# A change to a kernel

A Trainium2 kernel in raw Bass. Each change is traced through the code before it is run; then its result is given, and at the end why.

## The inputs

From the reference program:

~~~python
kernel_name = 'mk_macaron_d1_jaxref_r8_966d9e'
~~~

The reference program's inputs, by name, type and shape:

~~~text
L0_attn_hidden_states: float32 [16, 256, 128]
L0_attn_Wq: float32 [128, 128]
L0_attn_Wk: float32 [128, 128]
L0_attn_Wv: float32 [128, 128]
L0_attn_Wb: float32 [128, 4]
L0_attn_conv_q_w: float32 [128, 4]
L0_attn_conv_k_w: float32 [128, 4]
L0_attn_conv_v_w: float32 [128, 4]
L0_attn_ms_w3: float32 [128, 3]
L0_attn_ms_w15: float32 [128, 15]
L0_attn_ms_w31: float32 [128, 31]
L0_attn_kernel_mix_w: float32 [96, 32]
L0_attn_channel_mixer_w: float32 [128, 128]
L0_attn_fusion_w1: float32 [140, 256]
L0_attn_fusion_b1: float32 [256]
L0_attn_fusion_w2: float32 [256, 12]
L0_attn_fusion_b2: float32 [12]
L0_attn_o_norm_w: float32 [32]
L0_attn_Wo: float32 [128, 128]
L0_ffn_gate_w: float32 [8, 128]
L0_ffn_wi_gate: float32 [8, 512, 128]
L0_ffn_wi_up: float32 [8, 512, 128]
L0_ffn_wo: float32 [8, 128, 512]
~~~

## The kernel

This version passes the check below. Parts that the changes do not touch are left out, as marked.

~~~python
from contextlib import ExitStack
import numpy as np
import concourse.bass as bass
from concourse import mybir
F32 = mybir.dt.float32
F32R = mybir.dt.float32r
BF16 = mybir.dt.bfloat16
U32 = mybir.dt.uint32
ALU = mybir.AluOpType
ACT = mybir.ActivationFunctionType
AX = mybir.AxisListType
P = 128
BATCH, SEQ, D = 16, 256, 128
H, DH = 4, 32
CHUNK = 32
NT = BATCH * SEQ // P
TPP = 4
NPAIR = NT // TPP
PT = TPP * P
NCH = SEQ // CHUNK
QC = P // CHUNK
E, TOPK, F = 8, 2, 512
CAP = int(BATCH * SEQ / E * 1.25)
SLOTS = E * CAP
CT = CAP // P
HALF = CAP // 2
FT = F // P
TAPS = 4
PAD = TAPS - 1
LAGS = 31
MS = SEQ // P * LAGS
GRP = 8
YB = NT + 2 * TPP
NGRP = NT // GRP
NOUT = 3 * H
LN_EPS, L2_EPS, RMS_EPS = 1e-5, 1e-6, 1e-5
C_ID, C_HEAD, C_UP, C_ONE = 0, 128, 256, 384
C_NEG, C_INC, C_IOTA = 512, 544, 576
C_END = C_IOTA + E
def shape_constants():
    c = np.zeros((P, C_END), np.float32)
    p = np.arange(P)
    c[:, C_ID:C_ID + P] = np.eye(P)
    c[:, C_HEAD:C_HEAD + P] = p[:, None] // DH == p[None, :] // DH
    c[:, C_UP:C_UP + P] = p[:, None] < p[None, :]
    c[:, C_ONE:C_ONE + P] = 1.0
    e = np.arange(CHUNK)
    c[:, C_NEG:C_NEG + CHUNK] = -1.0 * (e[None, :] < p[:, None] % CHUNK)
    c[:, C_INC:C_INC + CHUNK] = p[:, None] % CHUNK <= e[None, :]
    c[:, C_IOTA:C_IOTA + E] = np.arange(E)
    return c
def bc(ap, shape):
    return ap.to_broadcast(list(shape))
class Memory:
    def __init__(self, nc, ctx):
        self.nc, self.ctx = nc, ctx
    def sb(self, name, shape, dt=F32):
        return self.ctx.enter_context(self.nc.sbuf_tensor(name, list(shape), dt))
    def ps(self, name, shape, dt=F32):
        return self.ctx.enter_context(self.nc.psum_tensor(name, list(shape), dt))
    def sem(self, name):
        return self.ctx.enter_context(self.nc.semaphore(name))
class Raw:
    def __init__(self, m):
        self.wqkv = m.sb("wqkv", [P, 3, D])
        self.taps = m.sb("taps", [P, TAPS, 3 * D])
        self.ms3, self.ms15, self.ms31 = m.sb("ms3", [P, 3]), m.sb("ms15", [P, 15]), m.sb("ms31", [P, 31])
        self.mixT = m.sb("mixT", [P, 3 * D])
        self.chan = m.sb("chan", [P, D])
        self.base = m.sb("base", [P, 3, D])
        self.wo, self.onorm = m.sb("wo_raw", [P, D]), m.sb("onorm", [P, 1])
    def loads(self, io, k):
        return [
            (self.wqkv[:], io.wqkv), (self.taps[:].rearrange("p a b -> p (a b)"), io.taps.partition_broadcast(P)),
            (self.ms3[:], io.ms3), (self.ms15[:], io.ms15), (self.ms31[:], io.ms31), (self.chan[:], io.chan),
            (self.wo[:], io.wo), (k.wb[:], io.wb), (k.w1[:], io.w1[0:D, :]), (k.w1s[:], io.w1[D:D + NOUT, :]),
            (k.b1[:], io.b1), (k.w2[:], io.w2.rearrange("(f p) n -> p f n", p=P)),
            (k.b2[:], io.b2.partition_broadcast(P)),
        ] + [(self.onorm[DH * h:DH * h + DH, :], io.onorm.rearrange("(d a) -> d a", a=1)) for h in range(H)] \
          + [(self.mixT[DH * h:DH * h + DH, 3 * DH * h:3 * DH * h + 3 * DH], io.mixT) for h in range(H)]
    def mix(self, pe, bank):
        for i in range(3):
            mm = pe.matmul(bank[:, i * D:i * D + D], self.mixT[:, i * D:i * D + D], self.chan[:], start=True, stop=True)
        return mm
    def fold(self, dve, k, part, folded):
        lag = lambda n: k.lag[:, n, :]
        if part == 0:
            for tap in range(TAPS):
                dve.tensor_tensor(k.wtap[:, tap, :], self.taps[:, tap, :],
                                  self.wqkv[:].rearrange("p a b -> p (a b)"), ALU.mult)
            dve.tensor_scalar(k.wout[:], self.wo[:], self.onorm[:, 0:1], None, ALU.mult)
            dve.wait_ge(folded, 1)
        if part < 2:
            for n in range(8) if part == 0 else range(8, LAGS):
                dve.tensor_scalar(lag(n), self.base[:, 2, :], self.ms31[:, 30 - n:31 - n], None,
                                  ALU.mult).then_inc(folded, 1)
        if part == 2:
            dve.wait_ge(folded, 1 + LAGS)
            for n in range(15):
                dve.scalar_tensor_tensor(lag(n), self.base[:, 1, :], self.ms15[:, 14 - n:15 - n], lag(n),
                                         ALU.mult, ALU.add).then_inc(folded, 1)
        if part == 3:
            dve.wait_ge(folded, 1 + LAGS + 15)
            for n in range(3):
                dve.scalar_tensor_tensor(lag(n), self.base[:, 0, :], self.ms3[:, 2 - n:3 - n], lag(n),
                                         ALU.mult, ALU.add)
class Steps:
    def __init__(self, eng, sem, base=0):
        self.eng, self.sem, self.base, self.n = eng, sem, base, 0
    def done(self, ins):
        self.n += 1
        ins.then_inc(self.sem, 1)
        self.eng.wait_ge(self.sem, self.base + self.n)
def wait_apart(eng, sem, value, beat):
    eng.wait_ge(sem, value)
    eng.sem_inc(beat, 1)
def layernorm_stats(dve, link, stat, mv, tiles, varied, beat):
    for j, tile in enumerate(tiles):
        last = dve.bn_stats(stat[:, j, :], tile)
    link(last)
    dve.sem_inc(beat, 1)
    for j in range(len(tiles)):
        last = dve.bn_aggr(mv[:, j, :], stat[:, j, :])
    last.then_inc(varied, 1)
def scatter(pool, k, io, j, c, sent):
    pool.indirect_dma_start(io.queue[c], bass.IndirectOffsetOnAxis(ap=k.slot[:, j, c:c + 1], axis=0),
                            k.xn[:, j, :], None, bounds_check=SLOTS - 1, oob_is_err=False).then_inc(sent, 16)
def gather(pool, io, c, slot, dst, got):
    pool.indirect_dma_start(dst, None, io.rows[c], bass.IndirectOffsetOnAxis(ap=slot, axis=0)).then_inc(got, 16)
def route(nc, io, keep, name, raw=None):
    k = keep
    with ExitStack() as ctx:
        m = Memory(nc, ctx)
        sem = lambda s: m.sem(f"{name}_{s}")
        sb = lambda s, shape, dt=F32: m.sb(f"{name}_{s}", shape, dt)
        stat, mv = sb("stat", [P, GRP, 6]), sb("mv", [P, GRP, 2])
        std, rstd = sb("std", [P, GRP]), sb("rstd", [P, GRP])
        xn = k.xn
        xnT = sb("xnT", [P, GRP * P])
        logit = sb("logit", [P, GRP, E])
        top, index = sb("top", [P, GRP, 8]), sb("index", [P, GRP, 8], U32)
        idx = sb("idx", [P, GRP, TOPK])
        hot = sb("hot", [P, GRP, TOPK, E], BF16)
        seen = [sb(f"seen{i}", [P, 1, TOPK * E], BF16) for i in range(2)]
        more = sb("more", [P, TOPK * E])
        prod, pos = sb("prod", [P, GRP * TOPK, E]), sb("pos", [P, GRP, TOPK])
        place, valid = sb("place", [P, GRP, TOPK]), sb("valid", [P, GRP, TOPK])
        gap, ratio, share = sb("gap", [P, GRP]), sb("ratio", [P, GRP]), sb("share", [P, GRP, TOPK])
        ptr = m.ps(f"{name}_ptr", [P, 2, 512])
        plog, ppos = m.ps(f"{name}_plog", [P, 512]), m.ps(f"{name}_ppos", [P, 512])
        chain, beat = sem("chain"), sem("beat")
# ... lines 152 to 155 left out
        CLEARS = 3
        if raw:
            zero = sb("zero", [P, SLOTS // P // 2 * D])
            xgot, cleared = [sem(f"xgot{i}") for i in range(2)], sem("cleared")
            cgot, wiped = sem("cgot"), sem("wiped")
        def clear(sp, c, done):
            queue = io.queue[c].rearrange("(p r) d -> p (r d)", p=P)
            half = SLOTS // P // 2 * D
            for n in range(2):
                sp.dma_start(queue[:, n * half:(n + 1) * half], zero[:]).then_inc(done, 16)
            sp.dma_start(io.rows[c][SLOTS:SLOTS + 1, :], zero[0:1, 0:D]).then_inc(done, 16)
        block = ctx.enter_context(nc.Block())
        @block.sync
        def _(sp):
            if raw:
                x = io.x.rearrange("(n p) d -> p n d", p=P)
                sp.dma_start(k.x[:, 0:GRP, :], x[:, 0:GRP, :]).then_inc(xgot[0], 16)
                sp.dma_start(k.const[:], io.const).then_inc(cgot, 16)
                sp.dma_start(k.gate[:], io.gate).then_inc(cgot, 16)
                sp.dma_start(k.x[:, GRP:NT, :], x[:, GRP:NT, :]).then_inc(xgot[1], 16)
                sp.wait_ge(wiped, 2)
                clear(sp, 0, cleared)
            for e in range(2):
                load_expert(sp, io, k.w[e], e, later)
            if raw:
                loads = raw.loads(io, k)
                for dst, src in loads:
                    sp.dma_start(dst, src).then_inc(later, 16)
                clear(sp, 1, later)
            sp.wait_ge(later, 16 * (2 + (len(loads) + CLEARS if raw else 0)))
        @block.vector
        def _(dve):
            steps = Steps(dve, chain)
            link = steps.done
            dve.memset(seen[0][:], 0.0)
            link(dve.memset(k.count[:], 0.0))
            def statistics(g):
                if raw and g < 2:
                    dve.wait_ge(xgot[g], 16)
                layernorm_stats(dve, link, stat, mv, [k.x[:, g * GRP + j, :] for j in range(GRP)], varied, beat)
            def normalise(g):
                dve.wait_ge(rooted, g + 1)
                link(dve.reciprocal(rstd[:], std[:]))
                for j in range(GRP):
                    last = dve.tensor_scalar(xn[:, g * GRP + j, :], k.x[:, g * GRP + j, :],
                                             mv[:, j, 0:1], rstd[:, j:j + 1], ALU.subtract, ALU.mult)
                last.then_inc(normed, 1)
            if raw:
                for i, eps in enumerate((LN_EPS, L2_EPS, RMS_EPS)):
                    dve.memset(k.eps[:, i:i + 1], eps)
                dve.memset(k.slot[:], 0)
            statistics(0)
            normalise(0)
            if raw:
                dve.wait_ge(cgot, 32)
                dve.tensor_copy(k.upper[:], k.const[:, C_UP:C_UP + P])
                dve.tensor_copy(k.ones[:], k.const[:, C_ONE:C_ONE + P])
            for g in range(NGRP):
# ... lines 214 to 229 left out
                if g + 1 < NGRP:
                    normalise(g + 1)
                    link(dve.tensor_reduce(more[:], hot[:].rearrange("p a b c -> p (b c) a"), AX.X, ALU.add))
                    link(dve.tensor_tensor(k.count[:], k.count[:], more[:], ALU.add))
                    link(dve.tensor_copy(seen[(g + 1) % 2][:, 0, :], k.count[:]))
                dve.wait_ge(placed, g + 1)
                link(dve.tensor_tensor(prod[:], ppos[:, 0:GRP * TOPK * E].rearrange("p (a b) -> p a b", b=E),
                                       hot[:].rearrange("p a b c -> p (a b) c"), ALU.mult))
                link(dve.tensor_reduce(pos[:].rearrange("p a b -> p (a b)"), prod[:], AX.X, ALU.add))
                dve.tensor_scalar(valid[:], pos[:], float(CAP), None, ALU.is_lt)
                link(dve.scalar_tensor_tensor(place[:], idx[:], float(CAP), pos[:], ALU.mult, ALU.add))
                link(dve.scalar_tensor_tensor(place[:], place[:], -float(SLOTS), valid[:], ALU.add, ALU.mult))
                dve.tensor_scalar(k.slot[:, g * GRP:(g + 1) * GRP, :], place[:], float(SLOTS), None,
                                  ALU.add).then_inc(slotted, 1)
                dve.wait_ge(powered, g + 1)
                link(dve.tensor_scalar(gap[:], ratio[:], 1.0, None, ALU.add))
                link(dve.reciprocal(share[:, :, 0], gap[:]))
                link(dve.tensor_tensor(share[:, :, 1], share[:, :, 0], ratio[:], ALU.mult))
                link(dve.scalar_tensor_tensor(k.share[:, g * GRP:(g + 1) * GRP, :], share[:], 0.5, valid[:],
                                              ALU.mult, ALU.mult))
        @block.scalar
        def _(act):
            def root(g):
                act.wait_ge(varied, g + 1)
                act.activation(std[:], mv[:, :, 1], ACT.Sqrt, bias=k.eps[:, 0:1]).then_inc(rooted, 1)
            root(0)
            for g in range(NGRP):
                for n in range(2):
                    act.wait_ge(turned, g * 2 + n + 1)
                    act.activation(xnT[:, n * 512:n * 512 + 512], ptr[:, n, :], ACT.Copy).then_inc(evac, 1)
                if g + 1 < NGRP:
                    root(g + 1)
                act.wait_ge(gapped, g + 1)
                act.activation(ratio[:], gap[:], ACT.Exp).then_inc(powered, 1)
        @block.tensor
        def _(pe):
            if raw:
                pe.wait_ge(cgot, 32)
            for g in range(NGRP):
                pe.wait_ge(normed, g + 1)
                for n in range(2):
                    for j in range(4):
                        mm = pe.transpose(ptr[:, n, j * P:j * P + P], xn[:, g * GRP + n * 4 + j, :],
                                          k.const[:, C_ID:C_ID + P])
                    mm.then_inc(turned, 1)
                pe.wait_ge(evac, 2 * g + 2)
                for j in range(GRP):
                    mm = pe.matmul(plog[:, j * E:j * E + E], xnT[:, j * P:j * P + P], k.gate[:], start=True, stop=True)
                mm.then_inc(scored, 1)
                pe.wait_ge(counted, g + 1)
                flat = hot[:].rearrange("p a b c -> p a (b c)")
                pe.matmul(ppos[:, 0:GRP * TOPK * E], k.upper[:], flat, start=True, stop=False)
                for j in range(GRP - 1):
                    pe.matmul(ppos[:, (j + 1) * TOPK * E:GRP * TOPK * E], k.ones[:],
                              bc(flat[:, j:j + 1, :], [P, GRP - 1 - j, TOPK * E]), start=False, stop=False)
                pe.matmul(ppos[:, 0:GRP * TOPK * E], k.ones[:], bc(seen[g % 2][:], [P, GRP, TOPK * E]),
                          start=False, stop=True).then_inc(placed, 1)
        @block.gpsimd
        def _(pool):
            if raw:
                pool.memset(zero[:], 0.0).then_inc(wiped, 1)
                pool.memset(raw.mixT[:], 0.0).then_inc(wiped, 1)
                pool.wait_ge(cleared, 16 * CLEARS)
            for g in range(NGRP):
                pool.wait_ge(slotted, g + 1)
                for j in range(g * GRP, (g + 1) * GRP):
                    scatter(pool, k, io, j, 0, sent)
            pool.wait_ge(sent, 16 * NT)
def load_expert(sp, io, w, e, got):
    sp.dma_start(w[:].rearrange("p a b -> p (a b)"), io.wexp[bass.ds(e * P, P), :]).then_inc(got, 16)
def experts(nc, io, keep, name, raw=None):
    k = keep
    with ExitStack() as ctx:
# ... lines 303 to 327 left out
        NQ = TOPK * E
        NB = 2 * FT
        SPLIT_AT = (4, 6)
        @block.sync
        def _(sp):
            for par in range(2):
                sp.sem_inc(wgot[par], 16)
            def load(c, e, par, weights=True):
                q = c * E + e
                wait_apart(sp, turned, q + 1, beat)
                sp.dma_start(xs[par][:], io.queue[c][bass.ds(e * CAP, CAP), :].rearrange(
                    "(s p) d -> p s d", p=P)).then_inc(xgot[par], 16)
                if weights:
                    wait_apart(sp, wfree, q - 1, beat)
                    load_expert(sp, io, w[par], e, wgot[par])
            def store(c, e, par):
                q = c * E + e
                wait_apart(sp, rready, 2 * q + 4, beat)
                sp.dma_start(io.rows[c][bass.ds(e * CAP, CAP), :].rearrange("(s p) d -> p s d", p=P),
                             rows[par][:]).then_inc(stored[c][par], 16)
            for c in range(TOPK):
                if c:
                    sp.wait_ge(sent, 16 * NT)
                for e in range(2):
                    load(c, e, e, weights=(c > 0))
                    if c:
                        store(c - 1, E - 2 + e, e)
                with sp.Fori(1, E // 2) as ee:
                    for par in range(2):
                        load(c, ee * 2 + par, par)
                        store(c, ee * 2 + par - 2, par)
            for e in range(2):
                store(TOPK - 1, E - 2 + e, e)
            for par in range(2):
                sp.wait_ge(stored[TOPK - 1][par], 16 * E // 2)
        @block.tensor
        def _(pe):
            pe.sem_inc(turned, 2)
            def turn(q, par, half):
                pe.wait_ge(xgot[par], 16 * half)
                for s in range(CT):
                    mm = pe.transpose(pt[:, s // 4, (s % 4) * P:(s % 4) * P + P], xs[par][:, s, :],
                                      k.const[:, C_ID:C_ID + P])
                mm.then_inc(turned, 1)
            def down(par, s):
                for f in range(FT):
                    mm = pe.matmul(po[:, s // 4, (s % 4) * P:(s % 4) * P + P], hid[par][:, f, s * P:s * P + P],
                                   w[par][:, 2, f * P:f * P + P], start=(f == 0), stop=(f == FT - 1))
                return mm
            def queue(q, par, half, follow):
                pe.wait_ge(evac, 2 * q + 2)
                pe.wait_ge(split, 4 * q + 4)
                for c in range(2):
                    for f in range(FT):
                        n = c * FT + f
                        pe.wait_ge(hfree, q * NB + n + 1)
                        cols = slice(c * HALF, c * HALF + HALF)
                        fs = slice(f * P, f * P + P)
                        for i, bank in enumerate((pg, pu)):
                            out = bank[n % 2][:, 0:HALF]
                            pe.matmul(out, whi[par][:, i, fs], xlo[par][:, cols], start=True, stop=False)
                            pe.matmul(out, wlo[par][:, i, fs], xhi[par][:, cols], start=False, stop=False)
                            pe.matmul(out, whi[par][:, i, fs], xhi[par][:, cols], start=False,
                                      stop=True).then_inc(gued, 1)
                if follow is not None:
                    turn(q + 1, 1 - par, follow)
                pe.wait_ge(rready, 2 * q + 2)
                pe.wait_ge(hfree, q * NB + FT + 2)
                for s in range(HALF // P):
                    down(par, s)
                pe.wait_ge(hfree, q * NB + NB + 2)
                for s in range(HALF // P, CT):
                    mm = down(par, s)
                mm.then_inc(downed, 1)
            turn(0, 0, 1)
            if raw:
                raw.mix(pe, pg[0]).then_inc(based, 1)
                pe.wait_ge(folded, 1)
            with pe.Fori(0, NQ // 2 - 1) as r:
                queue(r * 2, 0, r + 1, r + 1)
                queue(r * 2 + 1, 1, r + 1, r + 2)
            queue(NQ - 2, 0, NQ // 2, NQ // 2)
            queue(NQ - 1, 1, NQ // 2, None)
        @block.scalar
        def _(act):
            def evacuate(q, par):
                act.wait_ge(turned, q + 3)
                act.activation(xhi[par][:, 0:512], pt[:, 0, :], ACT.Copy).then_inc(evac, 1)
                act.activation(xhi[par][:, 512:CAP], pt[:, 1, 0:CAP - 512], ACT.Copy).then_inc(evac, 1)
            def high(par, half, i):
                act.wait_ge(wgot[par], 16 * half)
                act.activation(whi[par][:, i, :], w[par][:, i, :], ACT.Copy).then_inc(rounded, 1)
            def queue(q, par, follow):
                for n in range(NB):
                    act.wait_ge(gued, 2 * (q * NB + n) + 1)
                    act.activation(sg[n % 2][:], pg[n % 2][:, 0:HALF], ACT.Silu).then_inc(silued, 1)
                    if follow is not None and n in SPLIT_AT:
                        high(1 - par, follow, SPLIT_AT.index(n))
                if follow is not None:
                    evacuate(q + 1, 1 - par)
            high(0, 1, 0)
            high(0, 1, 1)
            evacuate(0, 0)
            with act.Fori(0, NQ // 2 - 1) as r:
                queue(r * 2, 0, r + 1)
                queue(r * 2 + 1, 1, r + 2)
            queue(NQ - 2, 0, NQ // 2)
            queue(NQ - 1, 1, None)
        @block.vector
        def _(dve):
            dve.sem_inc(hfree, 2)
            dve.sem_inc(rready, 2)
            def low_weights(q, par, i):
                dve.wait_ge(rounded, 2 * q + i + 1)
                dve.tensor_tensor(wlo[par][:, i, :], w[par][:, i, :], whi[par][:, i, :], ALU.subtract).then_inc(split, 1)
            def low_rows(q, par):
                dve.wait_ge(evac, 2 * q + 1)
                dve.tensor_tensor(xlo[par][:, 0:512], pt[:, 0, :], xhi[par][:, 0:512], ALU.subtract).then_inc(split, 1)
                dve.wait_ge(evac, 2 * q + 2)
                dve.tensor_tensor(xlo[par][:, 512:CAP], pt[:, 1, 0:CAP - 512], xhi[par][:, 512:CAP],
                                  ALU.subtract).then_inc(split, 1)
            def queue(q, par, follow=True):
                for n in range(NB):
                    c, f = n // FT, n % FT
                    dve.wait_ge(silued, q * NB + n + 1)
                    dve.wait_ge(gued, 2 * (q * NB + n) + 2)
                    dve.tensor_tensor(hid[par][:, f, c * HALF:c * HALF + HALF], sg[n % 2][:],
                                      pu[n % 2][:, 0:HALF], ALU.mult).then_inc(hfree, 1)
                    if follow and n in SPLIT_AT:
                        low_weights(q + 1, 1 - par, SPLIT_AT.index(n))
                if follow:
                    low_rows(q + 1, 1 - par)
                dve.wait_ge(downed, q + 1)
                dve.sem_inc(wfree, 1)
            def evacuate(q, par):
                flat = rows[par][:].rearrange("p a b -> p (a b)")
                dve.tensor_copy(flat[:, 0:512], po[:, 0, :]).then_inc(rready, 1)
                dve.tensor_copy(flat[:, 512:CAP], po[:, 1, 0:CAP - 512]).then_inc(rready, 1)
            if raw:
                dve.wait_ge(based, 1)
                dve.tensor_copy(raw.base[:].rearrange("p a b -> p (a b)"), pg[0][:, 0:3 * D]).then_inc(folded, 1)
            low_weights(0, 0, 0)
            low_weights(0, 0, 1)
            low_rows(0, 0)
            for c in range(TOPK):
                for e in range(2):
                    queue(c * E + e, e)
                    if c:
                        dve.wait_ge(stored[c - 1][e], 16 * E // 2)
                    evacuate(c * E + e, e)
                    if raw:
                        raw.fold(dve, k, 2 * c + e, folded)
                last = E // 2 - c
                with dve.Fori(1, last) as r:
                    for par in range(2):
                        q = c * E + r * 2 + par
                        queue(q, par)
                        dve.wait_ge(stored[c][par], r * 16)
                        evacuate(q, par)
            for par in range(2):
                queue(NQ - 2 + par, par, follow=(par == 0))
                dve.wait_ge(stored[TOPK - 1][par], (E // 2 - 1) * 16)
                evacuate(NQ - 2 + par, par)
        @block.gpsimd
        def _(pool):
            for j in range(NT):
                scatter(pool, k, io, j, 1, sent)
            for par in range(2):
                pool.wait_ge(stored[0][par], 16 * E // 2)
            for j in range(NT):
                gather(pool, io, 0, k.slot[:, j, 0:1], k.first[:, j, :], fetched)
            pool.wait_ge(fetched, 16 * NT)
def identities(eng, link, inv):
    link(eng.memset(inv[:], 0.0))
    link(eng.memset(inv[:].rearrange("p a b -> p (a b)")[:, 0:CHUNK * CHUNK:CHUNK + 1], 1.0))
def substitute(eng, link, nmat, inv, prod, first, last):
    for j in range(first, last):
        shape = [P, j + 1, CHUNK - 1 - j]
        part = prod[:, 0:shape[1] * shape[2]].rearrange("p (c i) -> p c i", c=shape[1])
        factor = nmat[:, j + 1:CHUNK, j:j + 1].rearrange("p i j -> p j i")
        link(eng.tensor_tensor(part, bc(inv[:, 0:j + 1, j:j + 1], shape), bc(factor, shape), ALU.mult))
        rest = inv[:, 0:j + 1, j + 1:CHUNK]
        link(eng.tensor_tensor(rest, rest, part, ALU.add))
def project(nc, io, keep):
    k = keep
    G = TPP * H
    with ExitStack() as ctx:
        m = Memory(nc, ctx)
        sem, sb = m.sem, m.sb
        slots = [sb(f"slots{i}", [P, TPP], U32) for i in range(2)]
        got = [sb(f"got{i}", [P, TPP, D]) for i in range(2)]
        stat, mv = sb("stat", [P, TPP, 6]), sb("mv", [P, TPP, 2])
        std, rstd = sb("std", [P, TPP]), sb("rstd", [P, TPP])
        xn = sb("pxn", [P, PT])
        xnT = sb("xnT", [P, 2, PAD + SEQ])
        qkv = sb("qkv", [P, TPP, 3 * D])
        tanhb, beta = sb("tanhb", [P, G]), sb("beta", [P, G])
        sq, ss = sb("sq", [P, TPP, 2 * D]), sb("ss", [P, 2 * G])
        rn = sb("rn", [P, 2 * G])
        qk = sb("qk", [P, TPP, 2 * D])
        kq = sb("kq", [P, 2, PT])
        vpad = [sb(f"vpad{i}", [P, 2, LAGS - 1 + SEQ]) for i in range(2)]
        kb, vb = sb("kb", [P, PT]), sb("vb", [P, PT])
        low, loc = sb("low", [P, G, CHUNK]), sb("loc", [P, G, CHUNK])
        nmat = sb("nmat", [P, CHUNK, CHUNK])
        inv = sb("inv", [P, CHUNK, CHUNK])
        prod = sb("prod", [P, CHUNK * CHUNK])
        px, pk, pv = (m.ps(f"pp{i}", [P, 512]) for i in range(3))
        pq = px
        pm = m.ps("pm", [P, 512])
        pa = m.ps("pa", [P, 4, 512])
        chain, beat = sem("chain"), sem("beat")
        gathered = [sem(f"gathered{i}") for i in range(2)]
# ... lines 541 to 549 left out
        NSAVE = 8
        NG = NPAIR // 2
        SPLIT = 15
        MS_AT = (0, 24, 29, 34, 50, MS)
        @block.gpsimd
        def _(pool):
            def collect_second(t, par):
                wait_apart(pool, indexed, t + 1, beat)
                for j in range(TPP):
                    gather(pool, io, 1, slots[par][:, j:j + 1], got[par][:, j, :], gathered[par])
            def weigh(t):
                pool.wait_ge(masked, t + 1)
                pool.tensor_tensor(low[:], low[:], bc(beta[:].unsqueeze(2), [P, G, CHUNK]),
                                   ALU.mult).then_inc(weighted, 1)
            collect_second(0, 0)
            with pool.Fori(0, NPAIR // 2 - 1) as r:
                for par in range(2):
                    collect_second(r * 2 + par + 1, 1 - par)
                    weigh(r * 2 + par)
            collect_second(NPAIR - 1, 1)
            weigh(NPAIR - 2)
            weigh(NPAIR - 1)
        @block.vector
        def _(dve):
            def index(t, par):
                return dve.tensor_copy(slots[par][:].rearrange("p (a b) -> p a b", b=1),
                                       k.slot[:, bass.ds(t * TPP, TPP), 1:2])
            def invert_part(link, r, par):
                if par == 0:
                    dve.wait_ge(ngot, r * 16)
                    dve.wait_ge(istored, r * 16)
                    identities(dve, link, inv)
                    substitute(dve, link, nmat, inv, prod, 0, SPLIT)
                else:
                    substitute(dve, link, nmat, inv, prod, SPLIT, CHUNK - 1)
                    dve.sem_inc(inverted, 1)
            def normalise(link, r, par):
# ... lines 587 to 590 left out
                for c in range(TOPK):
                    for j in range(TPP):
                        row = k.first[:, bass.ds(t * TPP + j, 1), :].rearrange("p a d -> p (a d)") if c == 0 \
                            else got[par][:, j, :]
                        last = dve.scalar_tensor_tensor(tile(j), row, k.share[:, bass.ds(t * TPP + j, 1), c], tile(j),
                                                        ALU.mult, ALU.add)
                    link(last)
                dve.sem_inc(indexed, 1)
# ... lines 599 to 601 left out
                for j in range(TPP):
                    last = dve.tensor_scalar(xn[:, j * D:j * D + D], tile(j), mv[:, j, 0:1], rstd[:, j:j + 1],
                                             ALU.subtract, ALU.mult)
                last.then_inc(normed, 1)
            def pair(link, r, par, invert, ahead=True):
# ... lines 607 to 610 left out
                dve.tensor_reduce(ss[:], sq[:].rearrange("p a (b c) -> p (a b) c", c=DH), AX.X,
                                  ALU.add).then_inc(summed, 1)
                dve.wait_ge(room, t + 1)
                link(dve.tensor_scalar(beta[:], tanhb[:], 0.5, 0.5, ALU.mult, ALU.add))
                dve.wait_ge(lengths, t + 1)
                link(dve.reciprocal(rn[:], rn[:]))
                for half in (1, 0):
                    part = slice(half * D, half * D + D)
                    dve.tensor_tensor(qk[:, :, part].rearrange("p a (b c) -> p a b c", c=DH),
                                      qkv[:, :, part].rearrange("p a (b c) -> p a b c", c=DH),
                                      bc(rn[:].rearrange("p (a b) -> p a b", a=TPP)[:, :, half * H:half * H + H]
                                         .unsqueeze(3), [P, TPP, H, DH]), ALU.mult).then_inc(scaled, 1)
                dve.wait_ge(turned3, 3 * t + 1)
                dve.tensor_copy(vpad[par][:, :, LAGS - 1:], pv[:].rearrange("p (b c) -> p b c", b=2)).then_inc(moved, 1)
                dve.wait_ge(turned3, 3 * t + 2)
                dve.tensor_copy(kq[:, 0, :], pk[:]).then_inc(moved, 1)
# ... lines 627 to 629 left out
                dve.tensor_tensor(kb[:].rearrange("p (a b c) -> p a b c", a=TPP, c=DH),
                                  heads(qk[:, :, D:2 * D]), b3, ALU.mult).then_inc(factors, 1)
                dve.tensor_tensor(vb[:].rearrange("p (a b c) -> p a b c", a=TPP, c=DH),
                                  heads(qkv[:, :, 2 * D:3 * D]), b3, ALU.mult).then_inc(factors, 1)
                if ahead:
                    normalise(link, r + par, 1 - par)
# ... lines 636 to 639 left out
                to = lambda ap: ap.rearrange("p (a h) c -> p h a c", h=H)
                dve.tensor_tensor(to(low[:]), gram(0), mask(C_NEG), ALU.mult).then_inc(masked, 1)
                link(dve.tensor_tensor(to(loc[:]), gram(1), mask(C_INC), ALU.mult))
                dve.sem_inc(factors, 1)
# ... lines 644 to 647 left out
            for par in range(2):
                dve.memset(vpad[par][:, :, 0:LAGS - 1], 0.0).then_inc(padded, 1)
            steps = Steps(dve, chain)
            normalise(steps.done, 0, 0)
            for par in range(2):
                pair(steps.done, 0, par, False)
            FIRST, LINKS = 18, 78
# ... lines 655 to 664 left out
        def _(act):
            def keep_ms(t):
                act.wait_ge(convolved, t + 1)
                act.activation(k.ms[:, bass.ds(t * TPP, TPP // 2), :].rearrange("p a b -> p (a b)"), pm[:, 0:SEQ],
                               ACT.Copy).then_inc(kept, 1)
            def root(t):
                act.wait_ge(varied, t + 1)
                act.activation(std[:], mv[:, :, 1], ACT.Sqrt, bias=k.eps[:, 0:1]).then_inc(rooted, 1)
            def pair(t):
                act.wait_ge(turned, t + 1)
                act.wait_ge(room, t + 1)
                act.activation(xnT[:, :, PAD:], px[:].rearrange("p (b c) -> p b c", b=2), ACT.Copy).then_inc(evac, 1)
                for j in range(TPP):
                    act.wait_ge(projected, t * TPP + j + 1)
                    act.activation(qkv[:, j, :], pa[:, j, 0:3 * D], ACT.Silu)
                    act.activation(tanhb[:, j * H:j * H + H], pa[:, j, 3 * D:3 * D + H], ACT.Tanh,
                                   scale=0.5).then_inc(silued, 1)
                act.wait_ge(silued, (t + 1) * TPP)
                act.activation(sq[:], qkv[:, :, 0:2 * D], ACT.Square).then_inc(squared, 1)
                act.wait_ge(summed, t + 1)
                act.activation(rn[:], ss[:], ACT.Sqrt, bias=k.eps[:, 1:2]).then_inc(lengths, 1)
                act.wait_ge(turned3, 3 * t + 3)
                act.activation(kq[:, 1, :], pq[:], ACT.Copy).then_inc(moved, 1)
            act.wait_ge(padded, 3)
            act.sem_inc(kept, 1)
            root(0)
            pair(0)
            root(1)
            with act.Fori(1, NPAIR - 1) as t:
                pair(t)
                root(t + 1)
                keep_ms(t - 1)
            pair(NPAIR - 1)
            for t in (NPAIR - 2, NPAIR - 1):
                keep_ms(t)
        @block.tensor
        def _(pe):
            ident = k.const[:, C_ID:C_ID + P]
            def convolve(t, par, part):
                if part == 0:
                    pe.wait_ge(kept, t + 1)
                for i in range(MS_AT[part], MS_AT[part + 1]):
                    j, lag = i // LAGS, i % LAGS
                    at = LAGS - 1 - lag + j * P
                    mm = pe.matmul(pm[:, j * P:j * P + P], vpad[par][:, 0, at:at + P], k.lag[:, lag, :],
                                   start=(lag == 0), stop=(lag == LAGS - 1))
                if part == len(MS_AT) - 2:
                    mm.then_inc(convolved, 1)
            def pair(t, par, before):
                fill = (lambda part: convolve(t - 1, 1 - par, part)) if before else (lambda part: None)
                fill(0)
                pe.wait_ge(normed, t + 1)
                for j in range(TPP):
                    mm = pe.transpose(px[:, j * P:j * P + P], xn[:, j * D:j * D + D], ident)
                mm.then_inc(turned, 1)
                fill(1)
                pe.wait_ge(evac, t + 1)
                pe.wait_ge(unmasked, t + 1)
                for j in range(TPP):
                    at = (j % 2) * P
                    for tap in range(TAPS):
                        pe.matmul(pa[:, j, 0:3 * D], xnT[:, j // 2, at + tap:at + tap + P], k.wtap[:, tap, :],
                                  start=(tap == 0), stop=(tap == TAPS - 1))
                    pe.matmul(pa[:, j, 3 * D:3 * D + H], xnT[:, j // 2, at + PAD:at + PAD + P], k.wb[:],
                              start=True, stop=True).then_inc(projected, 1)
                fill(2)
                pe.wait_ge(silued, (t + 1) * TPP)
                for j in range(TPP):
                    mm = pe.transpose(pv[:, j * P:j * P + P], qkv[:, j, 2 * D:3 * D], ident)
                mm.then_inc(turned3, 1)
                fill(3)
                for half, bank in ((1, pk), (0, pq)):
                    pe.wait_ge(scaled, 2 * t + 2 - half)
                    for j in range(TPP):
                        mm = pe.transpose(bank[:, j * P:j * P + P], qk[:, j, half * D:half * D + D], ident)
                    mm.then_inc(turned3, 1)
                fill(4)
                wait_apart(pe, moved, 3 * (t + 1), beat)
                for j in range(TPP):
                    for n in range(QC):
                        at = j * P + n * CHUNK
                        for h in range(H):
                            rows = slice(h * DH, h * DH + DH)
                            mm = pe.matmul(pa[n * CHUNK:n * CHUNK + CHUNK, h, j * 64:j * 64 + 64],
                                           kq[rows, 0, at:at + CHUNK], kq[rows, :, at:at + CHUNK],
                                           start=True, stop=True)
                mm.then_inc(grammed, 1)
            pe.sem_inc(unmasked, 1)
            pair(0, 0, False)
            pair(1, 1, True)
            with pe.Fori(1, NG) as r:
                pair(r * 2, 0, True)
                pair(r * 2 + 1, 1, True)
            for part in range(len(MS_AT) - 1):
                convolve(NPAIR - 1, 1, part)
        @block.sync
        def _(sp):
            def save(t, field, src):
                dst = io.pair[bass.ds(t * P, P), field * PT:field * PT + PT]
                if len(src.shape) == 3:
                    dst = dst.rearrange("p (a b) -> p a b", a=src.shape[1])
                sp.dma_start(dst, src).then_inc(saved, 16)
            def pair(t, par):
                wait_apart(sp, evac, t + 1, beat)
                save(t, 6, xnT[:, :, PAD:])
                wait_apart(sp, silued, (t + 1) * TPP, beat)
                save(t, 2, qkv[:, :, 2 * D:3 * D])
                wait_apart(sp, scaled, 2 * (t + 1), beat)
                save(t, 1, qk[:, :, D:2 * D])
                wait_apart(sp, moved, 3 * (t + 1), beat)
                save(t, 0, kq[:, 1, :])
                sp.dma_start(io.pair[bass.ds(t * P, P), 7 * PT:7 * PT + SEQ],
                             vpad[par][:, 1, LAGS - 1:]).then_inc(saved, 16)
                wait_apart(sp, factors, 3 * (t + 1), beat)
                save(t, 3, kb[:])
                save(t, 4, vb[:])
                save(t, 5, loc[:].rearrange("p a b -> p (a b)"))
                wait_apart(sp, weighted, t + 1, beat)
                for n in range(QC):
                    dst = io.low[bass.ds((t * QC + n) * G, G), :].rearrange("g (c e) -> c g e", e=CHUNK)
                    sp.dma_start(dst, low[n * CHUNK:n * CHUNK + CHUNK, :, :]).then_inc(nsaved, 16)
                wait_apart(sp, nsaved, (t + 1) * 16 * QC, beat)
                wait_apart(sp, saved, (t + 1) * 16 * NSAVE, beat)
                sp.sem_inc(room, 1)
            def reload(r):
                sp.dma_start(nmat[:].rearrange("p a b -> p (a b)"), io.low[bass.ds(r * P, P), :]).then_inc(ngot, 16)
            def store(r):
                wait_apart(sp, inverted, r + 1, beat)
                sp.dma_start(io.inv[bass.ds(r * P, P), :], inv[:].rearrange("p a b -> p (a b)")).then_inc(istored, 16)
            sp.sem_inc(room, 1)
            sp.sem_inc(istored, 16)
            for par in range(2):
                pair(par, par)
            with sp.Fori(1, NG) as r:
                reload(r - 1)
                for par in range(2):
                    pair(r * 2 + par, par)
                store(r - 1)
            sp.wait_ge(istored, 16 * NG)
class Fill:
    def __init__(self, solve, scan, start, logits, read, update):
        self.solve, self.scan, self.start, self.logits, self.read, self.update = solve, scan, start, logits, read, update
def attend(nc, io, keep):
    k = keep
    G = TPP * H
    with ExitStack() as ctx:
# ... lines 811 to 825 left out
        mix, part = sb("mix", [P, TPP, D]), sb("part", [P, TPP, D])
# ... lines 827 to 847 left out
        SOLVELOADS, SCANLOADS, GATELOADS = 2 + QC, 4, 2
        LINKS = 10
        LAST = NPAIR // 2 - 1
        FILL = Fill(solve=(14, 3, 3), scan=3, start=3, logits=2, read=2, update=2)
        @block.sync
        def _(sp):
            def load(t, dst, field, got):
                sp.dma_start(dst, io.pair[bass.ds(t * P, P), field * PT:field * PT + PT]).then_inc(got, 16)
            def load_solve(t):
                load(t, kb[:], 3, solvegot)
                load(t, vb[:], 4, solvegot)
                for n in range(QC):
                    src = io.inv[bass.ds((t * QC + n) * G, G), :].rearrange("g (e c) -> e g c", c=CHUNK)
                    sp.dma_start(inv[n * CHUNK:n * CHUNK + CHUNK, :, :], src).then_inc(solvegot, 16)
            def load_scan(t):
                load(t, qT[:], 0, scangot)
                load(t, kn[:], 1, scangot)
                load(t, loc[:].rearrange("p a b -> p (a b)"), 5, scangot)
                sp.dma_start(vpad[:, LAGS - 1:], io.pair[bass.ds(t * P, P), 7 * PT:7 * PT + SEQ]).then_inc(scangot, 16)
            def load_gate(t):
                wait_apart(sp, mixed, t + 1, beat)
                load(t, v[:].rearrange("p a b -> p (a b)"), 2, gategot)
                load(t, xnT[:], 6, gategot)
            sp.sem_inc(mixed, 1)
            sp.dma_start(nmat[:].rearrange("p a b -> p (a b)"), io.low[LAST * P:LAST * P + P, :]).then_inc(ngot, 16)
            load_solve(0)
            load_scan(0)
            for first, last in ((1, 2 * LAST), (2 * LAST, NPAIR)):
                with sp.Fori(first, last) as t:
                    wait_apart(sp, solved, t, beat)
                    load_solve(t)
                    load_gate(t - 1)
                    wait_apart(sp, out, t, beat)
                    load_scan(t)
                if first == 1:
                    sp.wait_ge(istored, 16)
            load_gate(NPAIR - 1)
        @block.gpsimd
        def _(pool):
            pool.wait_ge(ngot, 16)
            steps = Steps(pool, rowchain)
            identities(pool, steps.done, tinv)
            substitute(pool, steps.done, nmat, tinv, prod, 0, CHUNK - 1)
            pool.dma_start(io.inv[LAST * P:LAST * P + P, :], tinv[:].rearrange("p a b -> p (a b)")).then_inc(istored, 16)
        @block.tensor
        def _(pe):
# ... lines 894 to 903 left out
            def outputs(n, b):
# ... lines 905 to 914 left out
                return mm
            def convolve(first, count):
                for i in range(first, min(first + count, MS)):
                    j, lag = i // LAGS, i % LAGS
# ... lines 919 to 950 left out
            def turn_means(q):
                pe.wait_ge(meaned, q + 1)
                for j in range(TPP):
                    mm = pe.transpose(pf[0:NOUT, j * P:j * P + P], mean[:, j, :], ident)
                mm.then_inc(meanturned, 1)
# ... lines 956 to 973 left out
            def turn_mixture(q):
                pe.wait_ge(scaled, q + 1)
                for j in range(TPP):
                    mm = pe.transpose(pg[:, j * P:j * P + P], mix[:, j, :], ident)
                mm.then_inc(oturned, 1)
            def output(q):
                pe.wait_ge(okept, q + 1)
                for j in range(TPP):
                    mm = pe.matmul(pg[:, j * P:j * P + P], oT[:, j * P:j * P + P], k.wout[:], start=True, stop=True)
                mm.then_inc(done, 1)
# ... lines 984 to 1025 left out
        def _(dve):
# ... lines 1027 to 1037 left out
            def add_output(q):
                dve.wait_ge(done, q + 1)
                x = k.x[:, bass.ds(q * TPP, TPP), :].rearrange("p a b -> p (a b)")
                dve.tensor_tensor(x, x, pg[:], ALU.add).then_inc(added, 1)
            def lower(q, link):
                dve.wait_ge(gated, q + 1)
# ... lines 1044 to 1048 left out
            def weights(q, link):
                dve.wait_ge(powered, q + 1)
                link(dve.tensor_reduce(top[:], lg[:], AX.X, ALU.add))
                link(dve.reciprocal(top[:], top[:]))
                link(dve.tensor_tensor(lg[:], lg[:], bc(top[:].unsqueeze(2), [P, G, 3]), ALU.mult))
            def mix_first(q, link):
                dve.tensor_tensor(heads(mix[:]), heads(ms(q)), weight(0), ALU.mult)
                link(dve.tensor_tensor(heads(part[:]), heads(delta[:]), weight(1), ALU.mult))
            def mix_second(q, link):
                link(dve.tensor_tensor(mix[:], mix[:], part[:], ALU.add))
                link(dve.tensor_tensor(heads(part[:]), heads(v[:]), weight(2), ALU.mult))
            def mix_third(q, link):
                link(dve.tensor_tensor(mix[:], mix[:], part[:], ALU.add))
                dve.sem_inc(mixed, 1)
            def squares(q, link):
                dve.wait_ge(squared, q + 1)
                dve.tensor_reduce(ss[:], heads(sq[:]), AX.X, ALU.add).then_inc(summed, 1)
            def scale(q, link):
                dve.wait_ge(rooted, q + 1)
                link(dve.reciprocal(rs[:], rs[:]))
                dve.tensor_tensor(heads(mix[:]), heads(mix[:]), bc(rs[:].unsqueeze(2), [P, G, DH]),
                                  ALU.mult).then_inc(scaled, 1)
            gate_parts = ((1, lower), (2, weights), (3, mix_first), (4, mix_second), (5, mix_third), (6, squares),
                          (7, scale))
            def step(t, n):
# ... lines 1074 to 1079 left out
                for b in range(2):
                    if n < NCH - 1:
                        dve.wait_ge(updated[b], t * (NCH - 1) + n + 1)
                        dve.tensor_tensor(state[b][(n + 1) % 3][:], pstate[b][:, 0:D], k.const[:, C_HEAD:C_HEAD + P],
                                          ALU.mult).then_inc(stated[b], 1)
            def stage(t, gate, finish):
                if gate:
# ... lines 1087 to 1099 left out
                assert steps.n == (LINKS if gate else 0), steps.n
            dve.memset(vpad[:, 0:LAGS - 1], 0.0).then_inc(padded, 1)
            stage(0, False, False)
            stage(1, True, False)
# ... lines 1104 to 1112 left out
        def _(act):
            def keep_means(q):
                act.wait_ge(meanturned, q + 1)
                act.activation(meanT[:], pf[0:NOUT, :], ACT.Copy, scale=1.0 / DH).then_inc(meankept, 1)
            def gate(q):
                for f, bank in enumerate((pf, pg)):
                    act.wait_ge(hidden, q * 2 + f + 1)
                    act.activation(hdn[:, f, :], bank[:], ACT.Gelu, bias=k.b1[:, f:f + 1]).then_inc(gelued, 1)
                act.wait_ge(lowered, q + 1)
                act.activation(lg[:], lg[:], ACT.Exp).then_inc(powered, 1)
                act.wait_ge(mixed, q + 2)
                act.activation(sq[:], mix[:], ACT.Square).then_inc(squared, 1)
                act.wait_ge(summed, q + 1)
                act.activation(rs[:], ss[:], ACT.Sqrt, bias=k.eps[:, 2:3], scale=1.0 / DH).then_inc(rooted, 1)
                act.wait_ge(oturned, q + 1)
                act.activation(oT[:], pg[:], ACT.Copy).then_inc(okept, 1)
            def stage(t, with_gate):
                if with_gate:
                    keep_means(t - 1)
                act.wait_ge(solved, t + 1)
                act.activation(u[:].rearrange("p a b -> p (a b)"), po[:], ACT.Copy).then_inc(taken, 1)
                if with_gate:
                    gate(t - 1)
                act.wait_ge(out, t + 1)
                act.activation(delta[:].rearrange("p a b -> p (a b)"), po[:], ACT.Copy).then_inc(outed, 1)
                act.wait_ge(convolved, t + 1)
                act.activation(k.ms[:, bass.ds(t * TPP + 2, 2), :].rearrange("p a b -> p (a b)"), pm[:, 0:SEQ],
                               ACT.Copy).then_inc(outed, 1)
            stage(0, False)
            with act.Fori(1, NPAIR) as t:
                stage(t, True)
            keep_means(NPAIR - 1)
            gate(NPAIR - 1)
def collect(nc, io, keep):
    k = keep
    with ExitStack() as ctx:
# ... lines 1149 to 1153 left out
        @block.gpsimd
        def _(pool):
            for j in range(NT):
                gather(pool, io, 1, k.slot[:, j, 1:2], second[:, j, :], gathered[j // GRP])
        @block.vector
        def _(dve):
            for c in range(TOPK):
                for g in range(NGRP):
                    if c:
                        dve.wait_ge(gathered[g], GRP * 16)
                        dve.wait_ge(added, (g + 1) * GRP)
                    for j in range(g * GRP, (g + 1) * GRP):
                        row = second[:, j, :] if c else k.first[:, j, :]
                        dve.scalar_tensor_tensor(k.x[:, j, :], row, k.share[:, j, c:c + 1], k.x[:, j, :],
                                                 ALU.mult, ALU.add).then_inc(added, 1)
        @block.sync
        def _(sp):
            dst = io.out.rearrange("(n p) d -> p n d", p=P)
            for t in range(NPAIR):
                sp.wait_ge(added, NT + (t + 1) * TPP)
                sp.dma_start(dst[:, t * TPP:(t + 1) * TPP, :], k.x[:, t * TPP:(t + 1) * TPP, :]).then_inc(stored, 16)
            sp.wait_ge(stored, 16 * NPAIR)
class Kept:
    def __init__(self, m):
        self.x = m.sb("x", [P, NT, D])
        self.const = m.sb("const", [P, C_END])
        self.gate = m.sb("gate", [P, E])
        self.wb = m.sb("wb", [P, H])
        self.wtap = m.sb("wtap", [P, TAPS, 3 * D])
        self.w1, self.w1s = m.sb("w1", [P, 2 * D]), m.sb("w1s", [NOUT, 2 * D])
        self.b1 = m.sb("b1", [P, 2])
        self.w2, self.b2 = m.sb("w2", [P, 2, NOUT]), m.sb("b2", [P, NOUT])
        self.wout = m.sb("wout", [P, D])
        self.lag = m.sb("lag", [P, LAGS, D])
        self.eps = m.sb("eps", [P, 3])
        self.count = m.sb("count", [P, TOPK * E])
        self.slot = m.sb("slot", [P, YB, TOPK], U32)
        self.share = m.sb("share", [P, NT, TOPK])
        self.upper, self.ones = m.sb("upper", [P, P], BF16), m.sb("ones", [P, P], BF16)
        self.xn = m.sb("xn", [P, NT, D])
        self.first = m.sb("first", [P, NT, D])
        self.w = [m.sb(f"expert{i}", [P, 3, F]) for i in range(2)]
        self.ms = m.sb("ms", [P, NT, D])
class Dram:
    def __init__(self, nc, arrays):
        def given(n):
            v = arrays[n]
            return nc.dram_tensor(n + "_in", v.shape, mybir.dt.from_np(v.dtype), kind="ExternalInput").ap()
        def scratch(n, *shape):
            return nc.dram_tensor(n, shape, F32, kind="Internal").ap()
        self.x, self.const, self.gate, self.wexp = given("x"), given("const"), given("gate"), given("wexp")
        self.wqkv, self.taps, self.wb = given("wqkv"), given("taps"), given("wb")
        self.ms3, self.ms15, self.ms31 = given("ms3"), given("ms15"), given("ms31")
        self.mixT, self.chan = given("mixT"), given("chan")
        self.w1, self.b1, self.w2, self.b2 = given("w1"), given("b1"), given("w2"), given("b2")
        self.onorm, self.wo = given("onorm"), given("wo")
        self.out = nc.dram_tensor("out", (BATCH * SEQ, D), F32, kind="ExternalOutput").ap()
        self.queue = [scratch(f"queue{c}", SLOTS, D) for c in range(TOPK)]
        self.rows = [scratch(f"rows{c}", SLOTS + 1, D) for c in range(TOPK)]
        self.pair = scratch("pair", NPAIR * P, 7 * PT + SEQ)
        self.low = scratch("low_dram", BATCH * H * NCH, CHUNK * CHUNK)
        self.inv = scratch("inv_dram", BATCH * H * NCH, CHUNK * CHUNK)
# ... lines 1216 to 1231 left out
    wo = ff("wo").transpose(0, 2, 1).reshape(E, FT, P, D).transpose(0, 2, 1, 3).reshape(E, P, F)
# ... lines 1233 to 1246 left out
def build(nc, arrays):
    program(nc, Dram(nc, arrays))
# ... lines 1249 to 1257 left out
~~~

## The check

Each version is built for the chip and then run in the instruction-level simulator with its race detector on. The run must end, and the outputs must be finite and agree with the reference within bounds. A version can fail by a data race, a semaphore race, a deadlock, NaN or inf, wrong values, a read of memory that it has not written, or a refusal by the build. The simulator fills memory that was never written with NaN and refuses most reads of bytes that still belong to an earlier tile. The race detector takes semaphore waits and drains, with what follows from them, as order. Queue order serves between TensorE's matmuls and transposes, except in the row-tile case below; on another engine it does not order a compute instruction's write after an earlier compute instruction's read, whatever the distance. It also counts as data races, when nothing orders them, two engines on one PSUM bank and 32-partition quadrant, reads included; two matmuls from different row tiles of one tiling mode into one bank and quadrant; and two Pool instructions in which different Q7 cores both read or both write the same 16 partitions, the cores being counted from each operand's start partition. A wait on an engine's compute instruction covers its earlier compute instructions. Most reads of SBUF or PSUM bytes last written under another tensor's name are refused, padding included.

## Change 1, to the kernel above

~~~diff
--- before.py
+++ after.py
@@ -82,28 +82,27 @@
         for i in range(3):
             mm = pe.matmul(bank[:, i * D:i * D + D], self.mixT[:, i * D:i * D + D], self.chan[:], start=True, stop=True)
         return mm
-    def fold(self, dve, k, part, folded):
+    def fold(self, pool, k, folded):
         lag = lambda n: k.lag[:, n, :]
-        if part == 0:
-            for tap in range(TAPS):
-                dve.tensor_tensor(k.wtap[:, tap, :], self.taps[:, tap, :],
-                                  self.wqkv[:].rearrange("p a b -> p (a b)"), ALU.mult)
-            dve.tensor_scalar(k.wout[:], self.wo[:], self.onorm[:, 0:1], None, ALU.mult)
-            dve.wait_ge(folded, 1)
-        if part < 2:
-            for n in range(8) if part == 0 else range(8, LAGS):
-                dve.tensor_scalar(lag(n), self.base[:, 2, :], self.ms31[:, 30 - n:31 - n], None,
-                                  ALU.mult).then_inc(folded, 1)
-        if part == 2:
-            dve.wait_ge(folded, 1 + LAGS)
-            for n in range(15):
-                dve.scalar_tensor_tensor(lag(n), self.base[:, 1, :], self.ms15[:, 14 - n:15 - n], lag(n),
-                                         ALU.mult, ALU.add).then_inc(folded, 1)
-        if part == 3:
-            dve.wait_ge(folded, 1 + LAGS + 15)
-            for n in range(3):
-                dve.scalar_tensor_tensor(lag(n), self.base[:, 0, :], self.ms3[:, 2 - n:3 - n], lag(n),
-                                         ALU.mult, ALU.add)
+        for tap in range(TAPS):
+            pool.tensor_tensor(k.wtap[:, tap, :], self.taps[:, tap, :], self.wqkv[:].rearrange("p a b -> p (a b)"),
+                               ALU.mult)
+        pool.tensor_scalar(k.wout[:], self.wo[:], self.onorm[:, 0:1], None, ALU.mult)
+        pool.wait_ge(folded, 1)
+        sets = ((2, self.ms31, LAGS), (1, self.ms15, 15), (0, self.ms3, 3))
+        count = 1
+        for i, taps, size in sets:
+            for n in range(size):
+                dst = lag(n) if size == LAGS else k.ms[:, n, :]
+                pool.tensor_scalar(dst, self.base[:, i, :], taps[:, size - 1 - n:size - n], None,
+                                   ALU.mult).then_inc(folded, 1)
+            count += size
+            pool.wait_ge(folded, count)
+            if size < LAGS:
+                for n in range(size):
+                    pool.tensor_tensor(lag(n), lag(n), k.ms[:, n, :], ALU.add).then_inc(folded, 1)
+                count += size
+                pool.wait_ge(folded, count)
 class Steps:
     def __init__(self, eng, sem, base=0):
         self.eng, self.sem, self.base, self.n = eng, sem, base, 0
@@ -475,8 +474,6 @@
                     if c:
                         dve.wait_ge(stored[c - 1][e], 16 * E // 2)
                     evacuate(c * E + e, e)
-                    if raw:
-                        raw.fold(dve, k, 2 * c + e, folded)
                 last = E // 2 - c
                 with dve.Fori(1, last) as r:
                     for par in range(2):
@@ -492,6 +489,8 @@
         def _(pool):
             for j in range(NT):
                 scatter(pool, k, io, j, 1, sent)
+            if raw:
+                raw.fold(pool, k, folded)
             for par in range(2):
                 pool.wait_ge(stored[0][par], 16 * E // 2)
             for j in range(NT):
~~~

### Trace

1. The diff, hunk by hunk.
 - `Raw.fold` takes `pool` in place of `dve` and loses `part`. It writes `k.wtap` and `k.wout`. For each of (2, `ms31`, 31), (1, `ms15`, 15) and (0, `ms3`, 3) it makes products of `self.base[:, i, :]`. The first set goes to `k.lag`; the others go to `k.ms[:, n, :]` and are added into `k.lag`. It waits on `folded` at running counts.
 - In the vector block of `experts`, the call `raw.fold(dve, k, 2 * c + e, folded)` goes after each of the four head queues.
 - In the gpsimd block of `experts`, `raw.fold(pool, k, folded)` comes after the 32 scatters of choice 1 and before the wait on `stored[0]`.

2. Indices. Set one has size 31: n=0 uses `taps[:, 30:31]`, n=15 uses 15:16 and n=30 uses 0:1, equal to the old `30 - n:31 - n`. Set two has size 15: n=0 is 14:15, n=14 is 0:1. Set three: 2:3 down to 0:1. The base planes 2, 1, 0 match the old order. `k.ms` is [P, 32, 128] and n reaches 14 at most, so each slice is an in-bounds [P, 128]. All operands are fp32.

3. Values. The old code formed base times tap plus lag in one instruction; the new one makes the product, stores it as fp32, then adds. The addition order (31-tap, then 15, then 3) is kept. Any difference is at fp32 rounding scale, which would not approach a reference bound.

4. Counts on `folded`. The DVE copy of `pg[0]` into `raw.base` increments to 1. The pool then waits for 1.
 - Set one: 31 increments, `count` = 32, wait 32.
 - Set two: 15 products, `count` = 47, wait 47; 15 adds, `count` = 62, wait 62.
 - Set three: 3 products, 65, wait 65; 3 adds, 68, wait 68.
 The total is 1 + 31 + 30 + 6 = 68, so each wait is exactly reached and none is over.

5. Can another increment meet a wait early, now that two engines raise `folded`? `pe.wait_ge(folded, 1)` could only be met early by a pool increment, but every pool increment follows `pool.wait_ge(folded, 1)` on the same queue, and at that point only the DVE copy can have raised it. The wtap and wout instructions before that wait carry no increment. The wait at 32 needs the DVE's one and all 31 of the pool's, because the next pool increments are behind it. The same holds at 47, 62, 65 and 68. The old DVE increments went with the removed call, so none is left to interleave. Closed.

6. Inputs of the part before the first wait. `taps`, `wqkv`, `wo` and `onorm` are loaded by SP in `route` with `.then_inc(later, 16)`, and SP waits for `16 * (2 + (len(loads) + CLEARS if raw else 0))` at the end of that block, so the DMAs have landed before the block ends. `ms31`, `ms15` and `ms3` are in the same list. The four `onorm` loads cover partitions 0-31, 32-63, 64-95 and 96-127, so the `[P, 1]` scalar is fully written. `raw.base` is written whole by the copy of `pg[0][:, 0:3 * D]`, which the pool waits for.

7. Read after write inside the pool. The Trainium skill's GPSIMD page warns that consecutive Pool instructions do not act as a barrier between the cores, and asks for a semaphore wait where a different core produced the bytes. Do the adds meet that? `lag(n)` for the second set was produced before wait 32, and `k.ms[:, n, :]` before wait 47. For the third set, lag 0-2 were last written by adds before wait 62, and ms 0-2 by products before wait 65. Every read is behind a wait. The add writes `lag(n)` in place over its own first input, element on element.

8. Write after read inside the pool. The third set overwrites `k.ms[:, 0:3, :]`, read by the second set's adds and written by its products. `pool.wait_ge(folded, 62)` stands between, with all fifteen adds counted. Within one batch each instruction has its own n, so no slots meet. wtap writes go to separate taps.

9. Core counting. Could different Q7 cores touch the same 16 partitions? Every operand starts at partition 0 and spans 128, so core k stays on its native partitions throughout. Not met.

10. Who else uses the destinations during `experts`? Printed users of `k.ms` are the ACT writes `keep_ms` in `project` and the ACT writes in `attend`, with reads in gate code. Those are in other blocks. `k.lag` and `k.wtap` are read by PE in `project`, `k.wout` in `attend`. In `experts` the DVE, ACT, PE and SP lines use `w`, `hid`, `rows`, PSUM and `k.const`, among others, and none of these destinations. The scatter DMAs still in flight read `k.xn` and `k.slot`, which the fold does not write. The gathers write `k.first`. Lines of `experts` before `NQ = TOPK * E` are left out; by the printed uses they hold setup, and no verdict rests on them.

11. Does scratch in `k.ms` survive as wrong data? `project` writes slots `t * TPP` and the one after, `attend` writes `t * TPP + 2` and the next, so over t=0..7 all 32 slots are replaced. The tensor name is the same, `k.ms`, so no foreign-name read arises.

12. Completion before `project`. The last pool wait is 68, met only when the last adds are done, and a wait on an engine's compute instruction covers its earlier compute instructions, so the four wtap products and the wout product are covered too although they carry no increment. The old last three fold instructions had none.

13. Progress. Can the pool's wait at 1 close a cycle? The DVE copy needs `based`, which PE raises after `turn(0, 0, 1)`, needing `xgot[0]` from SP's first load. SP's choice-0 loads read `io.queue[0]`, complete in `route`. The SP wait `sp.wait_ge(sent, 16 * NT)` needs the scatters, which are issued before the fold. After the fold the pool waits for `stored[0]`, fed by SP. No other engine waits for a pool fold increment: PE needs only value 1. `fetched` gathers come later but only the pool waits for them. The DVE loses the waits at 1, 32 and 47, which were its own fold's, and `stored[c - 1][e]` stays. No cycle.

14. Legality. The pool uses `tensor_tensor` and `tensor_scalar` with SBUF operands only, so the PSUM ban on GpSimd is not touched; `base` has already been moved off `pg[0]`. `weigh` in `project` shows a pool fp32 `tensor_tensor` multiply. For `tensor_scalar` with a `[P, 1]` pointer on GpSimd, the Trainium skill does not say that it is refused or allowed, which leaves a small doubt. The fused form `scalar_tensor_tensor` is not used on the pool. No space is added.

15. Weighing. The riskiest new access is the reuse of `k.ms[:, 0:3, :]` as scratch, closed by the wait at 62 and by whole-slot rewriting later. The sharing of `folded` by DVE and pool is closed by `pool.wait_ge(folded, 1)`. What remains is the small doubt about the pool's pointer scalar. The forecast is that the version passes.

Verdict before the run: it passes the check (chance of passing: 88 in 100).

### Result

The version passed the check.

## Why change 1 passed

A near version was refused by the build:

~~~text
ValueError: I-2307: Engine Pool is invalid for TensorScalarPtr instruction. Must be DVE. A scalar_tensor_tensor runs only on the Vector engine (DVE), and the compiler refuses the program. Use nc.vector.scalar_tensor_tensor
  line 1218, in program: experts(nc, io, keep, "e1", raw)
  line 485, in experts: @block.gpsimd
  line 490, in _: raw.fold(pool, k, folded)
  line 97, in fold: pool.scalar_tensor_tensor(lag(n), self.base[:, 1, :], self.ms15[:, 14 - n:15 - n], lag(n),
~~~

From that version to this one:

~~~diff
--- before.py
+++ after.py
@@ -90,15 +90,18 @@
         pool.tensor_scalar(k.wout[:], self.wo[:], self.onorm[:, 0:1], None, ALU.mult)
         pool.wait_ge(folded, 1)
-        for n in range(LAGS):
-            pool.tensor_scalar(lag(n), self.base[:, 2, :], self.ms31[:, 30 - n:31 - n], None,
-                               ALU.mult).then_inc(folded, 1)
-        pool.wait_ge(folded, 1 + LAGS)
-        for n in range(15):
-            pool.scalar_tensor_tensor(lag(n), self.base[:, 1, :], self.ms15[:, 14 - n:15 - n], lag(n),
-                                      ALU.mult, ALU.add).then_inc(folded, 1)
-        pool.wait_ge(folded, 1 + LAGS + 15)
-        for n in range(3):
-            pool.scalar_tensor_tensor(lag(n), self.base[:, 0, :], self.ms3[:, 2 - n:3 - n], lag(n),
-                                      ALU.mult, ALU.add)
+        sets = ((2, self.ms31, LAGS), (1, self.ms15, 15), (0, self.ms3, 3))
+        count = 1
+        for i, taps, size in sets:
+            for n in range(size):
+                dst = lag(n) if size == LAGS else k.ms[:, n, :]
+                pool.tensor_scalar(dst, self.base[:, i, :], taps[:, size - 1 - n:size - n], None,
+                                   ALU.mult).then_inc(folded, 1)
+            count += size
+            pool.wait_ge(folded, count)
+            if size < LAGS:
+                for n in range(size):
+                    pool.tensor_tensor(lag(n), lag(n), k.ms[:, n, :], ALU.add).then_inc(folded, 1)
+                count += size
+                pool.wait_ge(folded, count)
 class Steps:
     def __init__(self, eng, sem, base=0):
~~~

The change moves the fold from the Vector engine to Pool, and it could most easily have broken on instruction legality. The rule comes from the near version's message: a `scalar_tensor_tensor` "runs only on the Vector engine (DVE)". The near version kept `pool.scalar_tensor_tensor(lag(n), self.base[:, 1, :], ...)` and the build refused it there. This version writes the product with `pool.tensor_scalar(dst, ...)` into `k.ms[:, n, :]`, then adds it with `pool.tensor_tensor(lag(n), lag(n), k.ms[:, n, :], ALU.add)`. Both forms were accepted.

Splitting the instruction adds a read of fresh Pool output and a reuse of scratch. The Trainium skill's GPSIMD page says consecutive Pool instructions are no barrier between cores and asks for a semaphore wait when another core wrote the bytes. Here every operand starts at partition 0, so each core stays on its own partitions. The waits at 32, 47, 62 and 65 also put every add behind its products, and the third set's overwrite of `k.ms` slots 0 to 2 behind the second set's adds.

`pool.wait_ge(folded, 1)` comes before every Pool increment of `folded`, so only the Vector copy into `raw.base` can meet value 1. No printed line of `experts` uses `k.ms`; `project` and `attend` later rewrite all 32 slots.

On a chip. No chip run of this version is shown, and a pass in the simulator leaves that open.

The trace in hindsight. The forecast was right. Step 14 decided it, noting that the fused form is not used on Pool; steps 4, 5, 7 and 8 closed the ordering that the split adds. The recount gives 1 + 31 + 30 + 6 = 68 increments, matching the last wait. The result settles step 14's open doubt for this builder: a Pool `tensor_scalar` with a `[P, 1]` operand is accepted. Step 10 leaned on left-out setup lines of `experts`, and on the left-out definition of `ms(q)` for its remark about later reads of `k.ms`; it said so only for the first.

To carry over. When work moves from the Vector engine to Pool, check each instruction form against what Pool accepts, `scalar_tensor_tensor` in particular. If a fused form is split, check that waits order the product, the add and any reuse of the scratch.
